# Decoder phases: attention, expert feed-forward and dynamic convolution on resident activations

A Trainium2 kernel in raw Bass, and a series of changes to it. Each change is traced through the code, then its result is given.

The activations stay in SBUF as `x_all`, 16 tiles of 128 rows, while attention, feed-forward and across-position phases update them in turn. In `ffn_phase` the sync engine loads expert weights into two `wts` buffers. The first pair's high part `whi` is made on ScalarE and later pairs' on GPSIMD, GPSIMD forms the remainder `wlo`, and TensorE sums three products per block. Each of four expert pairs is worked through in eight units (two experts, four column chunks of 512), with VectorE gating each result and GPSIMD adding it into `acc`. Counting semaphores order the engines; several are pre-incremented so that `past(i, u)` gives the count that a finished unit leaves, and `phase_semaphores` clears them when the phase ends.

## The inputs

The reference program's inputs, by name, type and shape:

~~~text
x: float32 [8, 256, 128]
ctx_1024: float32 [8, 256, 128]
L0_attn_Wq: float32 [128, 128]
L0_attn_Wk: float32 [128, 8]
L0_attn_Wv: float32 [128, 8]
L0_attn_Wo: float32 [128, 128]
L0_xattn_Wq: float32 [128, 128]
L0_xattn_bq: float32 [128]
L0_xattn_Wk: float32 [128, 128]
L0_xattn_bk: float32 [128]
L0_xattn_Wv: float32 [128, 128]
L0_xattn_bv: float32 [128]
L0_xattn_Wo: float32 [128, 128]
L0_xattn_bo: float32 [128]
L0_ffn_router_w: float32 [8, 128]
L0_ffn_w1: float32 [8, 512, 128]
L0_ffn_b1: float32 [8, 512]
L0_ffn_w2: float32 [8, 128, 512]
L0_ffn_b2: float32 [8, 128]
L1_attn_in_proj_w: float32 [384, 128]
L1_attn_in_proj_b: float32 [384]
L1_attn_out_proj_w: float32 [128, 256]
L1_attn_out_proj_b: float32 [128]
L1_attn_dyn_w: float32 [240, 128]
L1_attn_dyn_b: float32 [240]
L1_xattn_w_q: float32 [128, 128]
L1_xattn_w_kv: float32 [128, 256]
L1_xattn_w_proj: float32 [128, 128]
L1_xattn_w_rel: float32 [1, 16]
L1_ffn_scale: float32 [128]
L1_ffn_centroids: float32 [8, 128]
L1_ffn_up_w: float32 [8, 128, 512]
L1_ffn_down_w: float32 [8, 256, 128]
~~~

## The kernel

This version passes the check below. Parts that the changes do not touch are left out, as marked.

~~~python
from contextlib import ExitStack, contextmanager
import concourse.bass as bass
from concourse import mybir
F32 = mybir.dt.float32
BF16 = mybir.dt.bfloat16
F32R = mybir.dt.float32r
I32 = mybir.dt.int32
ALU = mybir.AluOpType
ACT = mybir.ActivationFunctionType
AX = mybir.AxisListType
P = 128
B, S, D = 8, 256, 128
H, HD = 16, 8
TILES = B * S // P
HALVES = S // P
LN_EPS = 1e-5
RMS_EPS = 1e-6
SCALE = HD ** -0.5
RSQRT_SEED = 1597463007.0
QUAD = 4
NQUAD = H // QUAD
SLOTS = 6
ROWS_QK = SLOTS * HD
ROW_REL = ROWS_QK
ROWS_MAX = 96
ROW_M = 96
ROWS_ALL = 98
VW = HD + 1
VCOLS = H * VW + 32
STACKS = 3
VBUFS = 4
SBANKS = 3
@contextmanager
def phase_semaphores(nc, name):
    taken = []
    def sem(nm):
        taken.append(nc.alloc_semaphore(f"{name}_{nm}"))
        return taken[-1]
# ... lines 39 to 41 left out
        def _(pool):
            nc.clear_and_free_semaphores(taken)
# ... lines 44 to 58 left out
NEWTON_STEPS = 14
SCORES_LAG = 6
TICK = (
# ... lines 62 to 95 left out
def attention_phase(nc, name, x_all, ident, layers, ctxT, scratch, stackQ, stackK, Vp):
    n = B * len(layers)
    with ExitStack() as ctx:
        def sb(nm, shape, dt):
            return ctx.enter_context(nc.sbuf_tensor(f"{name}_{nm}", shape, dt))
        def ps(nm, shape):
            return ctx.enter_context(nc.psum_tensor(f"{name}_{nm}", shape, F32))
# ... lines 103 to 124 left out
        W = []
# ... lines 126 to 181 left out
        STEPS = attention_steps(n)
# ... lines 183 to 202 left out
        def _(sp):
# ... lines 204 to 239 left out
            for kind, v, k in STEPS:
                if kind == "read_qk":
# ... lines 242 to 245 left out
                    for qk, groups in ((0, ((0, 1, 3), (1, 1, 2), (2, 1, 1))), (1, ((0, 3, 1), (0, 2, 1), (0, 1, 1)))):
                        slot = 0
                        for part, many, times in groups:
                            src = parts[:, part:part + many, qk, :]
                            if times > 1:
                                src = parts[:, part:part + 1, qk, :].to_broadcast([P, times, S])
                            m = many * times
                            sp.dma_start(scratch[v % 2, qk, slot:slot + m].rearrange("s p q -> p s q"), src)\
# ... lines 254 to 263 left out
        def _(pool):
            if rel is not None:
                pool.iota(pos[:, :], [[1, S]], base=0, channel_multiplier=0,
                          allow_small_or_imprecise_dtypes=True).then_inc(s_rel, 1)
            b1 = B * biased[0] if biased else 0
            for kind, v, k in STEPS:
                if kind == "stat":
                    lo, m = stat_tiles(v)
                    pool.wait_ge(s_stat, stats(v))
                    if v >= B:
                        pool.wait_ge(s_norm, v - B + 1)
                    newton_rsqrt(pool, s_newton, NEWTON_STEPS * (stats(v) - 1), mv[:, lo:lo + m, 1], 1.0, LN_EPS,
                                 rstd[:, lo:lo + m], [t[:, 0:m] for t in nt])
                elif kind == "read_qk":
                    pool.wait_ge(s_qk, v + 1)
                    if v >= 1:
                        pool.wait_ge(s_spill, 96 * v)
                    pool.tensor_tensor(parts[:, 1, :, :], qk32[:, :, :], parts[:, 0, :, :], ALU.subtract).then_inc(s_part, 1)
                    pool.tensor_tensor(r32[:, :, :], qk32[:, :, :], parts[:, 0, :, :], ALU.subtract).then_inc(s_part, 1)
                    pool.wait_ge(s_part, 2 * v + 2)
                    pool.tensor_tensor(parts[:, 2, :, :], r32[:, :, :], parts[:, 1, :, :], ALU.subtract).then_inc(s_parts, 1)
                    if v // B in biased:
                        xt = x_all[:, 2 * (v % B):2 * (v % B) + 2, :]
                        bo = W[v // B]["bo"][:, :, :].to_broadcast([P, HALVES, D])
                        if v == b1:
                            pool.wait_ge(s_bo, 1)
                        pool.wait_ge(s_norm, v + 1)
                        pool.tensor_tensor(xt, xt, bo, ALU.add).then_inc(s_xbias, 1)
        @block.scalar
# ... lines 293 to 347 left out
        def _(dve):
            if rel is not None:
# ... lines 350 to 361 left out
                step(dve.tensor_tensor(wparts[:, 2, :], wr1[:, :], wparts[:, 1, :], ALU.subtract))
                step(dve.tensor_copy(relrow[:, 0:3, :], wparts[:, :, :].to_broadcast([H, 3, S])))
                step(dve.tensor_scalar(relrow[:, 3, :], pos[:, :], -1.0, None, ALU.mult))
                step(dve.tensor_copy(relrow[:, 4, :], pos[:, :]))
            for kind, v, k in STEPS:
# ... lines 367 to 381 left out
                elif kind == "norm":
# ... lines 383 to 386 left out
                    for c in range(HALVES):
                        j = HALVES * (v % B) + c
                        ins = dve.tensor_scalar(xn[:, c, :], xt[:, c, :], mv[:, j, 0:1], rstd[:, j:j + 1],
                                                ALU.subtract, ALU.mult)
                    ins.then_inc(s_norm, 1)
                elif kind == "max":
                    m = H * v + k
# ... lines 394 to 405 left out
                elif kind == "read_fin":
# ... lines 407 to 415 left out
                    dve.tensor_tensor(on[:, :, k * 64:(k + 1) * 64].rearrange("p q (h d) -> p q h d", d=HD),
                                      grouped[:, :, :, 0:HD], rec[:, :, :, :].to_broadcast([P, HALVES, 8, HD]),
                                      ALU.mult).then_inc(s_on, 1)
                elif kind == "read_out":
# ... lines 420 to 424 left out
        def _(pe):
# ... lines 426 to 431 left out
            for kind, v, k in STEPS:
                p = v % 2
                if kind == "xnt":
                    pe.wait_ge(s_norm, v + 1)
                    if v >= 3:
                        pe.wait_ge(s_mlo, v - 2)
                    elif v >= 1:
                        pe.wait_ge(s_xnT, v)
                    for c in range(HALVES):
                        ins = pe.transpose(miscA[:, c * P:(c + 1) * P], xn[:, c, :], ident[:, :])
                    ins.then_inc(s_xnT_mm, 1)
                elif kind == "qk":
# ... lines 444 to 534 left out
def attention_buffers(nc):
    with ExitStack() as ctx:
        def sb(nm, shape, dt):
            return ctx.enter_context(nc.sbuf_tensor(nm, shape, dt))
# ... lines 539 to 553 left out
CHUNKS = 4
CT = TILES // CHUNKS
CN = CT * P
E = 8
class Norm:
    def __init__(self, sb, ps, sem):
        self.bn = sb("bn", [P, TILES, 6], F32)
        self.mv = sb("mv", [P, TILES, 2], F32)
        self.nt = [sb(f"nt{i}", [P, TILES - CT], F32) for i in range(2)]
        self.rstd = sb("rstd", [P, TILES], F32)
        self.xnT = sb("xnT", [P, TILES * P], F32)
# ... lines 565 to 567 left out
        self.s_newton = sem("s_newton")
        self.s_norm = sem("s_norm")
        self.s_turn = sem("s_turn")
        self.s_xnT = sem("s_xnT")
def norm_stats(dve, n, x_all):
    for c in range(CHUNKS):
        for i in range(CT * c, CT * c + CT):
            dve.bn_stats(n.bn[:, i, :], x_all[:, i, :]).then_inc(n.s_bn, 1)
        dve.wait_ge(n.s_bn, CT * (c + 1))
        for i in range(CT * c, CT * c + CT):
            ins = dve.bn_aggr(n.mv[:, i, :], n.bn[:, i, :])
        ins.then_inc(n.s_stat, 1)
def norm_rstd(pool, n, base=0, src=None, ready=None, gain=1.0, eps=LN_EPS, out=None):
    out = n.rstd if out is None else out
    for g, (lo, hi) in enumerate(((0, CT), (CT, TILES))):
        if ready is None:
            pool.wait_ge(n.s_stat, hi // CT)
        else:
            ready(hi)
# ... lines 587 to 589 left out
def rstd_steps(c, base=0):
    return base + NEWTON_STEPS * min(c + 1, 2)
def norm_turn(pe, n, c, src, ident):
    pe.wait_ge(n.s_norm, c + 1)
    if c >= 2:
        pe.wait_ge(n.s_xnT, c - 1)
    for i in range(CT):
        ins = pe.transpose(n.turnP[c % 2][:, i * P:(i + 1) * P], src(i), ident[:, :])
    ins.then_inc(n.s_turn, 1)
def norm_copy(act, n, c):
    act.wait_ge(n.s_turn, c + 1)
    act.activation(n.xnT[:, c * CN:(c + 1) * CN], n.turnP[c % 2][:, :], ACT.Copy).then_inc(n.s_xnT, 1)
def ffn_phase(nc, name, x_all, ident, gated, experts, router, rms_scale, gate_scratch):
    n_up = 4
    n_down = 2 if gated else 4
    w_cols = experts.shape[2]
    M_COLS = (n_up + n_down) * P
    with ExitStack() as ctx:
        def sb(nm, shape, dt=F32):
            return ctx.enter_context(nc.sbuf_tensor(f"{name}_{nm}", shape, dt))
        def ps(nm, shape):
            return ctx.enter_context(nc.psum_tensor(f"{name}_{nm}", shape, F32))
        sem = ctx.enter_context(phase_semaphores(nc, name))
        n = Norm(sb, ps, sem)
        acc = sb("acc", [P, TILES * P])
        xn = acc[:, :].rearrange("p (t d) -> p t d", d=D)
        xhi = sb("xhi", [P, TILES * P], F32R)
        xlo = sb("xlo", [P, TILES * P], F32R)
        rT = sb("rT", [P, E])
        iota = sb("iota", [P, 1, E])
        lg = sb("lg", [P, TILES, E])
        lg2 = sb("lg2", [P, TILES, E])
        t8 = sb("t8", [P, TILES, E])
        first = sb("first", [P, TILES, E])
        second = sb("second", [P, TILES, E])
        gates = sb("gates", [P, TILES, E])
        best = sb("best", [P, TILES, 1])
        at = sb("at", [P, TILES, 1])
        best2 = sb("best2", [P, TILES, 1])
        g1 = sb("g1", [P, TILES, 1])
        g2 = sb("g2", [P, TILES, 1])
        gT = sb("gT", [P, P])
        gb = [sb(f"gb{i}", [P, TILES, P]) for i in range(2)]
        wts = [sb(f"wts{i}", [P, w_cols]) for i in range(2)]
        whi = [sb(f"whi{i}", [P, M_COLS], F32R) for i in range(2)]
        wlo = [sb(f"wlo{i}", [P, M_COLS], F32R) for i in range(2)]
        one = sb("one", [P, 1])
        bias = [sb(f"bias{i}", [P, n_up + 1]) for i in range(2)]
        h32 = [sb(f"h32{i}", [P, CN]) for i in range(2)]
        hhi = [sb(f"hhi{i}", [P, n_down, CN], F32R) for i in range(2)]
        hlo = [sb(f"hlo{i}", [P, n_down, CN], F32R) for i in range(2)]
        sg = [sb(f"sg{i}", [P, CN]) for i in range(2)] if gated else None
        y = [sb(f"y{i}", [P, CN]) for i in range(2)]
        if gated:
            xs = [sb(f"xs{i}", [P, CT, D]) for i in range(2)]
            sq = sb("sq", [P, D])
            ms = sb("ms", [P, TILES])
            rms = sb("rms", [P, TILES])
            nx = sb("nx", [P, TILES, 1])
            scale_b = sb("scale_b", [P, D])
            rT2 = sb("rT2", [P, E])
            ones = sb("ones", [P, P])
        hP = [ps(f"hP{i}", [P, CN]) for i in range(n_up)]
        yP = [ps(f"yP{i}", [P, CN]) for i in range(2)]
        routeP = yP[0]
        nyP = yP[1]
        s_in = sem("s_in")
        s_setup = sem("s_setup")
        s_sq = sem("s_sq")
        s_ms = sem("s_ms")
        s_xh = sem("s_xh")
        s_skip = sem("s_skip")
        s_rT2 = sem("s_rT2")
        s_logit = sem("s_logit")
        s_route = sem("s_route")
        s_ed = sem("s_ed")
        s_spill = sem("s_spill")
        s_gb = [sem("s_gb0"), sem("s_gb1")]
        s_wts = [sem("s_wts0"), sem("s_wts1")]
        s_whi0 = sem("s_whi0")
        s_whi = sem("s_whi")
        s_split = [sem("s_split0"), sem("s_split1")]
        s_xlo = sem("s_xlo")
        s_gates = sem("s_gates")
        s_gT_mm = sem("s_gT_mm")
        s_gT = sem("s_gT")
        s_clear = sem("s_clear")
        s_up = sem("s_up")
        s_sg = sem("s_sg")
        s_h = sem("s_h")
        s_hi = sem("s_hi")
        s_lo = sem("s_lo")
        s_down = sem("s_down")
        s_y = sem("s_y")
        s_acc = sem("s_acc")
        s_back = sem("s_back")
        s_x = sem("s_x")
        U = 2 * CHUNKS
        PAIRS = E // 2
        def past(i, u, k=0, per_unit=1):
            return i * (U * per_unit) + (u + 2) * per_unit + k + 1
        block = ctx.enter_context(nc.Block())
        @block.sync
        def _(sp):
            sp.dma_start(rT[:, :], router).then_inc(s_in, 16)
            if gated:
                sp.dma_start(scale_b[:, :], rms_scale.partition_broadcast(P)).then_inc(s_in, 16)
            for e in range(2):
                sp.dma_start(wts[e][:, :], experts[e]).then_inc(s_wts[e], 16)
            sp.wait_ge(s_gT, 1)
            sp.dma_start(gate_scratch, gT[:, :]).then_inc(s_spill, 16)
            sp.wait_ge(s_spill, 16)
            by_expert = gate_scratch.rearrange("(t e) p -> e t p", e=E)
            for e in range(2):
                sp.dma_start(gb[e][:, :, :], by_expert[e].partition_broadcast(P)).then_inc(s_gb[e], 16)
            with sp.Fori(0, PAIRS - 1) as i:
                for e in range(2):
                    sp.wait_ge(s_split[e], i + 1)
                    sp.dma_start(wts[e][:, :], experts[bass.ds(i * 2 + 2 + e, 1), :, :].rearrange("o p n -> p (o n)"))\
                        .then_inc(s_wts[e], 16)
                for e in range(2):
                    sp.wait_ge(s_y, past(i, CHUNKS * e + CHUNKS - 1))
                    sp.dma_start(gb[e][:, :, :], by_expert[bass.ds(i * 2 + 2 + e, 1), :, :]
                                 .rearrange("o t p -> (o t) p").partition_broadcast(P)).then_inc(s_gb[e], 16)
        @block.gpsimd
        def _(pool):
            pool.sem_inc(s_acc, 2)
            pool.memset(one[:, :], 1.0)
            pool.iota(iota[:, 0, :], [[1, E]], base=0, channel_multiplier=0,
                      allow_small_or_imprecise_dtypes=True).then_inc(s_setup, 1)
            if gated:
                pool.memset(ones[:, :], 1.0).then_inc(s_setup, 1)
            norm_rstd(pool, n)
            def columns(part):
                return slice(0, n_up * P) if part == 0 else slice(n_up * P, M_COLS)
            def split(e, part, k):
                cols = columns(part)
                one_b = one[:, :].to_broadcast([P, cols.stop - cols.start])
                pool.tensor_tensor(whi[e][:, cols], wts[e][:, cols], one_b, ALU.mult).then_inc(s_whi, 1)
                pool.wait_ge(s_whi, k)
                finish(e, part)
            def finish(e, part):
                cols = columns(part)
                ins = pool.tensor_tensor(wlo[e][:, cols], wts[e][:, cols], whi[e][:, cols].bitcast(F32), ALU.subtract)
                if part == 1 and not gated:
                    ins = pool.tensor_copy(bias[e][:, :], wts[e][:, M_COLS:w_cols])
                if part == 1:
                    ins.then_inc(s_split[e], 1)
            if gated:
                pool.tensor_tensor(ms[:, :], n.mv[:, :, 1], n.rstd[:, :], ALU.mult).then_inc(s_ms, 1)
                pool.wait_ge(s_ms, 1)
                pool.tensor_tensor(ms[:, :], ms[:, :], n.rstd[:, :], ALU.mult).then_inc(s_ms, 1)
                norm_rstd(pool, n, base=2 * NEWTON_STEPS, src=ms, ready=lambda tiles: pool.wait_ge(s_ms, 2),
                          eps=RMS_EPS, out=rms)
            for e in range(2):
                pool.wait_ge(s_wts[e], 16)
                pool.wait_ge(s_whi0, e + 1)
                for part in range(2):
                    finish(e, part)
            if gated:
                for c in range(CHUNKS):
                    xt = x_all[:, CT * c:CT * c + CT, :]
                    pool.wait_ge(s_xh, c + 1)
                    pool.tensor_tensor(xt, xt, xn[:, CT * c:CT * c + CT, :], ALU.add).then_inc(s_skip, 1)
                pool.wait_ge(s_skip, CHUNKS)
                pool.wait_ge(n.s_norm, CHUNKS)
            pool.wait_ge(n.s_turn, CHUNKS)
            pool.memset(acc[:, :], 0.0).then_inc(s_clear, 1)
            pool.wait_ge(s_clear, 1)
            def add_up(i, u):
                cols = slice((u % CHUNKS) * CN, (u % CHUNKS + 1) * CN)
                pool.wait_ge(s_y, past(i, u))
                pool.wait_ge(s_acc, past(i, u - 2))
                pool.tensor_tensor(acc[:, cols], acc[:, cols], y[u % 2][:, :], ALU.add).then_inc(s_acc, 1)
            add_up(0, 0)
            add_up(0, 1)
            with pool.Fori(0, PAIRS - 1) as i:
                for u in range(2, U + 2):
                    add_up(i, u)
                    e, part = divmod(u - CHUNKS, CHUNKS)
                    if u >= CHUNKS and part < 2:
                        if part == 0:
                            pool.wait_ge(s_wts[e], i * 16 + 32)
                            pool.wait_ge(s_down, past(i, CHUNKS * e + CHUNKS - 1))
                            pool.wait_ge(s_y, past(i, CHUNKS * e + CHUNKS - 1))
                        split(e, part, i * 4 + 1 + 2 * e + part)
            for u in range(2, U):
                add_up(PAIRS - 1, u)
        @block.scalar
        def _(act):
            act.sem_inc(s_hi, 2 * n_down)
            if gated:
                act.sem_inc(s_sg, 2 * n_down)
            for e in range(2):
                act.wait_ge(s_wts[e], 16)
                act.activation(whi[e][:, :], wts[e][:, 0:M_COLS], ACT.Copy).then_inc(s_whi0, 1)
            def turned(c):
                cols = slice(c * CN, (c + 1) * CN)
                act.wait_ge(n.s_turn, c + 1)
                act.activation(n.xnT[:, cols], n.turnP[c % 2][:, :], ACT.Copy)
                act.activation(xhi[:, cols], n.turnP[c % 2][:, :], ACT.Copy).then_inc(n.s_xnT, 1)
            if gated:
                for c in range(CHUNKS):
                    act.wait_ge(n.s_norm, c + 1)
                    for i in range(CT * c, CT * c + CT):
                        if i:
                            act.wait_ge(s_sq, i)
                        act.activation(sq[:, :], xs[c % 2][:, i % CT, :], ACT.Square, accum_out=nx[:, i, :]).then_inc(s_sq, 1)
                    turned(c)
                act.wait_ge(s_in, 32)
                act.activation(rT2[:, :], rT[:, :], ACT.Square).then_inc(s_rT2, 1)
            else:
                for c in range(CHUNKS):
                    turned(c)
            def unit(i, u):
                if gated:
                    for k in range(n_down):
                        act.wait_ge(s_up, i * (U * n_up) + u * n_up + 2 * k + 1)
                        act.wait_ge(s_h, past(i, u - 1, k, n_down))
                        act.activation(sg[k][:, :], hP[2 * k][:, :], ACT.Silu).then_inc(s_sg, 1)
                for k in range(n_down):
                    if gated:
                        act.wait_ge(s_h, past(i, u, k, n_down))
                    else:
                        e = u // CHUNKS
                        act.wait_ge(s_up, i * (U * n_up) + u * n_up + k + 1)
                        act.wait_ge(s_lo, past(i, u, k - 2, n_down))
                        act.activation(h32[k % 2][:, :], hP[k][:, :], ACT.Gelu, bias=bias[e][:, k:k + 1])
                    if k == 0:
                        act.wait_ge(s_down, past(i, u - 2))
                    if gated:
                        act.activation(hhi[u % 2][:, k, :], h32[k % 2][:, :], ACT.Copy).then_inc(s_hi, 1)
                    else:
                        act.activation(hhi[u % 2][:, k, :], hP[k][:, :], ACT.Gelu, bias=bias[e][:, k:k + 1])\
                            .then_inc(s_hi, 1)
            unit(0, 0)
            if not gated:
                act.wait_ge(s_route, ROUTE_TWO)
                act.activation(g2[:, :, :], best2[:, :, :], ACT.Exp).then_inc(s_ed, 1)
            for u in range(1, U):
                unit(0, u)
            with act.Fori(1, PAIRS) as i:
                for u in range(U):
                    unit(i, u)
        @block.vector
        def _(dve):
            dve.sem_inc(s_lo, 2 * n_down)
            dve.sem_inc(s_y, 2)
            if gated:
                dve.sem_inc(s_h, 2 * n_down)
            norm_stats(dve, n, x_all)
            for c in range(CHUNKS):
                dve.wait_ge(n.s_newton, rstd_steps(c))
                dve.wait_ge(n.s_stat, c + 1)
                for i in range(CT * c, CT * c + CT):
                    ins = dve.tensor_scalar(xn[:, i, :], x_all[:, i, :], n.mv[:, i, 0:1], n.rstd[:, i:i + 1],
                                            ALU.subtract, ALU.mult)
                ins.then_inc(s_xh if gated else n.s_norm, 1)
            if gated:
                dve.wait_ge(s_in, 32)
                for c in range(CHUNKS):
                    dve.wait_ge(n.s_newton, rstd_steps(c, 2 * NEWTON_STEPS))
                    dve.wait_ge(s_xh, c + 1)
                    if c >= 2:
                        dve.wait_ge(n.s_turn, c - 1)
                        dve.wait_ge(s_sq, CT * (c - 1))
                    for i in range(CT * c, CT * c + CT):
                        ins = dve.scalar_tensor_tensor(out=xs[c % 2][:, i % CT, :], in0=xn[:, i, :], scalar=rms[:, i:i + 1],
                                                       in1=scale_b[:, :], op0=ALU.mult, op1=ALU.mult)
                    ins.then_inc(n.s_norm, 1)
            def route():
                k = 0
# ... lines 862 to 866 left out
                full = [P, TILES, E]
                io = iota[:, :, :].to_broadcast(full)
                def first_of(values, extreme, reduce, onehot):
                    step(dve.tensor_reduce(extreme[:, :, :], values[:, :, :], AX.X, reduce))
                    step(dve.tensor_tensor(t8[:, :, :], values[:, :, :], extreme[:, :, :].to_broadcast(full), ALU.is_equal))
                    step(dve.scalar_tensor_tensor(out=t8[:, :, :], in0=t8[:, :, :], scalar=-float(E), in1=io,
                                                  op0=ALU.mult, op1=ALU.add))
                    step(dve.tensor_reduce(at[:, :, :], t8[:, :, :], AX.X, ALU.min))
                    step(dve.tensor_scalar(at[:, :, :], at[:, :, :], float(E), None, ALU.add))
                    ins = dve.tensor_tensor(onehot[:, :, :], io, at[:, :, :].to_broadcast(full), ALU.is_equal)
                    if onehot is gates:
                        ins.then_inc(s_gates, 1)
# ... lines 879 to 882 left out
                if gated:
                    dve.wait_ge(s_sq, TILES)
                    step(dve.tensor_copy(lg2[:, 0, :], nyP[:, 0:E]))
                    step(dve.tensor_tensor(t8[:, :, :], lg2[:, 0:1, :].to_broadcast(full), nx[:, :, :].to_broadcast(full), ALU.add))
                    step(dve.scalar_tensor_tensor(out=lg[:, :, :], in0=routeP[:, 0:P].rearrange("p (t e) -> p t e", e=E), scalar=-2.0,
                                                  in1=t8[:, :, :], op0=ALU.mult, op1=ALU.add))
                    first_of(lg, best, ALU.min, gates)
                else:
# ... lines 891 to 900 left out
                    step(dve.tensor_tensor(g2[:, :, :], g2[:, :, :], g1[:, :, :], ALU.mult))
                    step(dve.tensor_tensor(first[:, :, :], first[:, :, :], g1[:, :, :].to_broadcast(full), ALU.mult))
                    step(dve.tensor_tensor(second[:, :, :], second[:, :, :], g2[:, :, :].to_broadcast(full), ALU.mult))
                    dve.tensor_tensor(gates[:, :, :], first[:, :, :], second[:, :, :], ALU.add).then_inc(s_gates, 1)
            def cut(i, u):
# ... lines 906 to 915 left out
            def combine(i, u):
                e, c = divmod(u % U, CHUNKS)
                if u >= 0 and c == 0:
                    dve.wait_ge(s_gb[e], i * 16 + 16)
                gate = gb[e][:, CT * c:CT * c + CT, :].rearrange("p t q -> p (t q)")
                dve.wait_ge(s_down, past(i, u))
                dve.wait_ge(s_acc, past(i, u - 2))
# ... lines 923 to 927 left out
            for c in range(CHUNKS):
                cols = slice(c * CN, (c + 1) * CN)
                dve.wait_ge(n.s_xnT, c + 1)
                dve.tensor_tensor(xlo[:, cols], n.xnT[:, cols], xhi[:, cols].bitcast(F32), ALU.subtract).then_inc(s_xlo, 1)
            cut(0, 0)
            route()
# ... lines 934 to 943 left out
            for c in range(CHUNKS):
                dve.wait_ge(s_back, c + 1)
                if gated:
                    dve.wait_ge(s_skip, c + 1)
                xt = x_all[:, CT * c:CT * c + CT, :]
                dve.tensor_tensor(xt, hP[c][:, :].rearrange("p (t d) -> p t d", d=D), xt, ALU.add).then_inc(s_x, 1)
        @block.tensor
        def _(pe):
            pe.sem_inc(s_down, 2)
            def product(dst, e, blk, hi, lo, start, stop):
                cols = slice(blk * P, (blk + 1) * P)
                pe.matmul(dst, whi[e][:, cols], hi, start=start, stop=False)
                pe.matmul(dst, whi[e][:, cols], lo, start=False, stop=False)
                return pe.matmul(dst, wlo[e][:, cols], hi, start=False, stop=stop)
            def up(i, u):
                e, c = divmod(u % U, CHUNKS)
                cols = slice(c * CN, (c + 1) * CN)
                if c == 0:
                    pe.wait_ge(s_split[e], i + u // U + 1)
                for k in range(n_up):
                    if gated:
                        blk = (2 if k % 2 == 0 else 0) + k // 2
                        pe.wait_ge(s_sg if k % 2 == 0 else s_h, past(i, u - 1, k // 2, n_down))
                    else:
                        blk = k
                        pe.wait_ge(s_hi, past(i, u - 1, k, n_down))
                    product(hP[k][:, :], e, blk, xhi[:, cols], xlo[:, cols], True, True).then_inc(s_up, 1)
            def down(i, u):
                pe.wait_ge(s_y, past(i, u - 2))
                for k in range(n_down):
                    pe.wait_ge(s_lo, past(i, u, k, n_down))
                    ins = product(yP[u % 2][:, :], u // CHUNKS, n_up + k, hhi[u % 2][:, k, :], hlo[u % 2][:, k, :],
                                  k == 0, k == n_down - 1)
                ins.then_inc(s_down, 1)
            src = (lambda c, i: xs[c % 2][:, i, :]) if gated else (lambda c, i: xn[:, CT * c + i, :])
            for c in range(CHUNKS):
                norm_turn(pe, n, c, lambda i: src(c, i), ident)
            pe.wait_ge(n.s_xnT, CHUNKS)
            pe.wait_ge(s_xlo, CHUNKS)
            up(0, 0)
            pe.wait_ge(s_in, 32 if gated else 16)
            if gated:
                pe.wait_ge(s_rT2, 1)
                pe.wait_ge(s_setup, 2)
                pe.matmul(nyP[:, 0:E], ones[:, :], rT2[:, :], start=True, stop=True)
            for i in range(TILES):
                ins = pe.matmul(routeP[:, i * E:(i + 1) * E], n.xnT[:, i * P:(i + 1) * P], rT[:, :], start=True, stop=True)
            ins.then_inc(s_logit, 1)
            pe.wait_ge(s_gates, 1)
            pe.transpose(n.turnP[0][:, 0:P], gates[:, :, :].rearrange("p t e -> p (t e)"), ident[:, :]).then_inc(s_gT_mm, 1)
            with pe.Fori(0, PAIRS - 1) as i:
                for u in range(U):
                    up(i, u + 1)
                    down(i, u)
            for u in range(U - 1):
                up(PAIRS - 1, u + 1)
                down(PAIRS - 1, u)
            down(PAIRS - 1, U - 1)
            pe.wait_ge(s_acc, E * CHUNKS + 2)
            for c in range(CHUNKS):
                for i in range(CT):
                    j = CT * c + i
                    ins = pe.transpose(hP[c][:, i * P:(i + 1) * P], acc[:, j * P:(j + 1) * P], ident[:, :])
                ins.then_inc(s_back, 1)
ROUTE_TWO = 15
T = B
TAPS = 15
def across_phase(nc, name, x_all, ident, w_in, b_in, w_dyn, b_dyn, w_out, b_out):
    with ExitStack() as ctx:
        def sb(nm, shape, dt=F32):
            return ctx.enter_context(nc.sbuf_tensor(f"{name}_{nm}", shape, dt))
        def ps(nm, shape):
            return ctx.enter_context(nc.psum_tensor(f"{name}_{nm}", shape, F32))
        sem = ctx.enter_context(phase_semaphores(nc, name))
        n = Norm(sb, ps, sem)
        xn = [sb(f"xn{i}", [P, CT, D]) for i in range(2)]
        win = sb("win", [P, 3 * D])
        bin_b = sb("bin_b", [P, 3 * D])
# ... lines 1022 to 1070 left out
        HT = T // 2
# ... lines 1072 to 1075 left out
        def _(sp):
            sp.dma_start(win[:, :], w_in).then_inc(s_w, 16)
            sp.dma_start(bin_b[:, :], b_in.partition_broadcast(P)).then_inc(s_w, 16)
            sp.dma_start(wdyn[:, :], w_dyn).then_inc(s_w, 16)
            sp.dma_start(bdyn_b[:, :], b_dyn.partition_broadcast(P)).then_inc(s_w, 16)
            sp.dma_start(wout[:, :, :], w_out.rearrange("(c k) n -> k c n", k=P)).then_inc(s_w, 16)
            sp.dma_start(bout_b[:, 0, :], b_out.partition_broadcast(P)).then_inc(s_w, 16)
        @block.gpsimd
        def _(pool):
            norm_rstd(pool, n)
            pool.wait_ge(s_w, 96)
            pool.wait_ge(n.s_norm, CHUNKS)
            pool.tensor_tensor(x_all[:, :, :], x_all[:, :, :], bout_b[:, :, :].to_broadcast([P, TILES, D]), ALU.add)\
                .then_inc(s_xb, 1)
            for half in range(HALVES):
                pool.wait_ge(s_taps, half + 1)
                tap = taps[half][:, :, :].rearrange("p (t h) k -> p t h k", h=H)
                for t in range(T):
                    m = half * T + t
                    if m >= 2:
                        pool.wait_ge(s_conv, m - 1)
                    w = tap[:, t, :, T - 1 - t:2 * T - 1 - t].rearrange("p h (s o) -> p s h o", o=1)
                    pool.tensor_tensor(cproduct[m % 2][:, :, :].rearrange("p s (h d) -> p s h d", d=HD),
                                       qkv[half][:, :, 2 * D:].rearrange("p s (h d) -> p s h d", d=HD),
                                       w.to_broadcast([P, T, H, HD]), ALU.mult).then_inc(s_cprod, 1)
        @block.scalar
        def _(act):
            for c in range(CHUNKS):
                norm_copy(act, n, c)
            for half in range(HALVES):
                for t in range(T):
                    m = half * T + t
                    act.wait_ge(s_vT_mm, m + 1)
                    if m >= 2:
                        act.wait_ge(s_dyn_mm, m - 1)
                    act.activation(vT[m % 2][:, :], turnP[:, 0, :], ACT.Copy).then_inc(s_vT, 1)
                act.wait_ge(s_tmax, 2 * half + 2)
                tap = taps[half][:, :, :].rearrange("p a b -> p (a b)")
                act.activation(tap, tap, ACT.Exp).then_inc(s_texp, 1)
            for half in range(HALVES):
                act.wait_ge(s_amax, 2 * half + 2)
                flat = score[:, :, :, :].rearrange("p a b c -> p (a b c)")
                act.activation(flat, flat, ACT.Exp, scale=SCALE).then_inc(s_aexp, 1)
                for t in range(T):
                    m = half * T + t
                    act.wait_ge(s_cat_mm, m + 1)
                    if m >= 2:
                        act.wait_ge(s_out_mm, m - 1)
                    act.activation(catT[m % 2][:, :, :], turnP[:, :, :], ACT.Copy).then_inc(s_cat, 1)
        @block.vector
        def _(dve):
            norm_stats(dve, n, x_all)
            for c in range(CHUNKS):
                dve.wait_ge(n.s_newton, rstd_steps(c))
                dve.wait_ge(n.s_stat, c + 1)
                if c >= 2:
                    dve.wait_ge(n.s_turn, c - 1)
                for i in range(CT):
                    j = CT * c + i
                    ins = dve.tensor_scalar(xn[c % 2][:, i, :], x_all[:, j, :], n.mv[:, j, 0:1], n.rstd[:, j:j + 1],
                                            ALU.subtract, ALU.mult)
                ins.then_inc(n.s_norm, 1)
            dve.wait_ge(s_w, 96)
            def project(half):
# ... lines 1140 to 1150 left out
            def tap_max(half):
# ... lines 1152 to 1156 left out
                dve.tensor_tensor(taps[half][:, :, :], taps[half][:, :, :],
                                  tstat[:, :, :].to_broadcast([P, T * H, TAPS]), ALU.subtract).then_inc(s_tmax, 1)
            def tap_sum(half):
                dve.wait_ge(s_texp, half + 1)
# ... lines 1161 to 1164 left out
            def scores(half):
                if half:
                    dve.wait_ge(s_weigh, T * half)
                for t in range(T):
# ... lines 1169 to 1171 left out
                    if half and t < 2:
                        dve.wait_ge(s_att, T * half)
                    q = qkv[half][:, t:t + 1, 0:D].to_broadcast([P, T, D])
                    dve.tensor_tensor(product[t % 2][:, :, :], q, qkv[half][:, :, D:2 * D], ALU.mult).then_inc(s_prod, 1)
                    dve.wait_ge(s_prod, m + 1)
# ... lines 1177 to 1194 left out
            def weigh(half):
                for t in range(T):
# ... lines 1197 to 1202 left out
                    dve.tensor_tensor(product[t % 2][:, :, :].rearrange("p s (h d) -> p s h d", d=HD),
                                      qkv[half][:, :, 2 * D:].rearrange("p s (h d) -> p s h d", d=HD),
                                      w.to_broadcast([P, T, H, HD]), ALU.mult).then_inc(s_weigh, 1)
                    if t == HT:
                        normalise(half, 0)
                normalise(half, 1)
            def normalise(half, j):
                g = 2 * half + j
                ts = slice(HT * j, HT * (j + 1))
                for c, (done, src, r, ready, out) in enumerate((
# ... lines 1213 to 1217 left out
                    dve.tensor_tensor(cat[:, ts, c, :].rearrange("p t (h d) -> p t h d", d=HD),
                                      src[:, :, :].rearrange("p t (h d) -> p t h d", d=HD),
                                      r[:, ts, :, :].to_broadcast([P, HT, H, HD]), ALU.mult).then_inc(out, 1)
            def residual(half):
                for t in range(T):
# ... lines 1223 to 1243 left out
        def _(pe):
            for c in range(CHUNKS):
                norm_turn(pe, n, c, lambda i: xn[c % 2][:, i, :], ident)
            pe.wait_ge(s_w, 96)
            pe.wait_ge(n.s_xnT, CHUNKS)
            def into(m):
                half, t = divmod(m, T)
                at = (HALVES * t + half) * P
                if m >= 2:
                    pe.wait_ge(s_qkv, m - 1)
                pe.matmul(inP[m % 2][:, :], n.xnT[:, at:at + P], win[:, :], start=True, stop=True).then_inc(s_in_mm, 1)
            into(0)
            for m in range(HALVES * T):
                half, t = divmod(m, T)
                if m + 1 < HALVES * T:
                    into(m + 1)
                pe.wait_ge(s_qkv, m + 1)
                if m:
                    pe.wait_ge(s_vT, m)
                pe.transpose(turnP[:, 0, :], qkv[half][:, t, 2 * D:], ident[:, :]).then_inc(s_vT_mm, 1)
                pe.wait_ge(s_vT, m + 1)
                if m >= 2:
                    pe.wait_ge(s_dyn, m - 1)
                pe.matmul(outD(m), vT[m % 2][:, :], wdyn[:, :], start=True, stop=True).then_inc(s_dyn_mm, 1)
            pe.wait_ge(s_dyn, HALVES * T)
            def add_up(dst, product, ready, m, done):
                pe.wait_ge(ready, m + 1)
                for s in range(T):
                    ins = pe.matmul(dst[:, m % HT, :], ident[:, :], product[:, s, :], start=(s == 0), stop=(s == T - 1))
                ins.then_inc(done, 1)
            for half in range(HALVES):
                for t in range(T):
                    m = half * T + t
                    if m % HT == 0 and m:
                        pe.wait_ge(s_attn, m // HT)
                        pe.wait_ge(s_convn, m // HT)
                    add_up(attP, product[t % 2], s_weigh, m, s_att)
                    add_up(convP, cproduct[m % 2], s_cprod, m, s_conv)
                for t in range(T):
                    m = half * T + t
                    pe.wait_ge(s_attn, 2 * half + t // HT + 1)
                    pe.wait_ge(s_convn, 2 * half + t // HT + 1)
                    if m:
                        pe.wait_ge(s_cat, m)
                    for c in range(2):
                        ins = pe.transpose(turnP[:, c, :], cat[:, t, c, :], ident[:, :])
                    ins.then_inc(s_cat_mm, 1)
                    pe.wait_ge(s_cat, m + 1)
                    if m:
                        pe.wait_ge(s_x, m)
                    for c in range(2):
                        ins = pe.matmul(outP[:, :], catT[m % 2][:, c, :], wout[:, c, :], start=(c == 0), stop=(c == 1))
                    ins.then_inc(s_out_mm, 1)
def build_decoder(nc, a, out):
    with ExitStack() as ctx:
        def sb(name, shape, dt=F32):
            return ctx.enter_context(nc.sbuf_tensor(name, shape, dt))
        x_all = sb("x_all", [P, TILES, D])
        ident = sb("ident", [P, P])
        part_scratch = nc.dram_tensor("part_scratch", [2, 2, SLOTS, P, S], BF16, kind="Internal").ap()
        rel_scratch = nc.dram_tensor("rel_scratch", [2, 6, H, S], BF16, kind="Internal").ap()
        gate_scratch = nc.dram_tensor("gate_scratch", [TILES * E, P], F32, kind="Internal").ap()
        s_in = ctx.enter_context(nc.semaphore("s_in"))
        s_ident = ctx.enter_context(nc.semaphore("s_ident"))
        s_out = ctx.enter_context(nc.semaphore("s_out"))
        s_zeros = ctx.enter_context(nc.semaphore("s_zeros"))
        s_ones = ctx.enter_context(nc.semaphore("s_ones"))
        stackQ, stackK, Vp = ctx.enter_context(attention_buffers(nc))
        with ExitStack() as kv:
            ctxT = kv.enter_context(nc.sbuf_tensor("ctxT_sb", [P, B * S], F32))
            with nc.Block() as block:
                @block.sync
                def _(sp):
                    sp.dma_start(x_all[:, :, :], a["x"].rearrange("(t p) d -> p t d", p=P)).then_inc(s_in, 16)
                    sp.dma_start(ctxT[:, :], a["ctxT"]).then_inc(s_in, 16)
                    sp.wait_ge(s_in, 32)
                @block.vector
                def _(dve):
                    clear_stacks(dve, stackQ, stackK, s_zeros)
                @block.gpsimd
                def _(pool):
                    pool.memset(ident[:, :], 0.0).then_inc(s_ident, 1)
                    pool.wait_ge(s_ident, 1)
                    pool.affine_select(out=ident[:, :], in_=ident[:, :], compare_op=ALU.not_equal, fill=1.0,
                                       base=0, pattern=[[-1, P]], channel_multiplier=1).then_inc(s_ident, 1)
                    pool.wait_ge(s_ident, 2)
                    set_ones(pool, stackK, Vp, s_ones)
# ... lines 1331 to 1338 left out
        with ExitStack() as kv:
            ctxT = kv.enter_context(nc.sbuf_tensor("ctxT_sb1", [P, B * S], F32))
            with nc.Block() as block:
                @block.sync
                def _(sp):
                    sp.dma_start(ctxT[:, :], a["ctxT"]).then_inc(s_in, 16)
                    sp.wait_ge(s_in, 48)
# ... lines 1346 to 1351 left out
            def _(sp):
                sp.dma_start(out.rearrange("(t p) d -> p t d", p=P), x_all[:, :, :]).then_inc(s_out, 16)
                sp.wait_ge(s_out, 16)
def kernel(**inputs):
# ... lines 1356 to 1359 left out
    def by_dim(w):
        return w.reshape(-1, H, HD).transpose(0, 2, 1).reshape(-1, D)
# ... lines 1362 to 1365 left out
    arrays = {
        "x": i["x"].reshape(-1, D), "ctxT": i["ctx_1024"].reshape(-1, D).T,
        "shared_wq": by_dim(i["L0_attn_Wq"]), "shared_wk": by_dim(np.tile(i["L0_attn_Wk"], (1, H))),
# ... lines 1369 to 1386 left out
    aps = {k: nc.dram_tensor(k, v.shape, mybir.dt.from_np(v.dtype), kind="ExternalInput").ap() for k, v in arrays.items()}
    out = nc.dram_tensor("out", (B * S, D), F32, kind="ExternalOutput").ap()
# ... lines 1389 to 1392 left out
~~~

## The check

Each version is built for the chip and then run in the instruction-level simulator with its race detector on. The run must end, and the outputs must be finite and agree with the reference within bounds. A version can fail by a data race (a PSUM bank conflict among them), a semaphore race, a deadlock, NaN or inf, wrong values, a read of memory that it has not written, or a refusal by the build. The simulator fills memory that was never written with NaN and refuses most reads of bytes that still belong to an earlier tile.

## Change 1, to the kernel above

~~~diff
--- before.py
+++ after.py
@@ -724,8 +724,7 @@
                 return slice(0, n_up * P) if part == 0 else slice(n_up * P, M_COLS)
             def split(e, part, k):
                 cols = columns(part)
-                one_b = one[:, :].to_broadcast([P, cols.stop - cols.start])
-                pool.tensor_tensor(whi[e][:, cols], wts[e][:, cols], one_b, ALU.mult).then_inc(s_whi, 1)
+                pool.tensor_copy(whi[e][:, cols], wts[e][:, cols]).then_inc(s_whi, 1)
                 pool.wait_ge(s_whi, k)
                 finish(e, part)
             def finish(e, part):
~~~

In `split`, the product of `wts[e]` with the broadcast `one` that fills `whi[e]` becomes a `tensor_copy` on the same engine, with the same increment of `s_whi`. Two things are to be checked: whether the copy into the F32R `whi[e]` leaves the high part that `wlo[e]` and the matmuls need, and whether `s_whi` still reaches `k` before `finish` reads `whi[e]`.

`whi[e]` is `F32R` and `wts[e]` is `F32`. The Trainium skill's "GPSIMD Engine Reference" says that ordinary elementwise work is computed in fp32, and a product with 1.0 leaves an fp32 value unchanged. The high part therefore came from the write into an `F32R` destination, and the copy keeps source, destination and columns. The first pair of experts already gets its high part from a plain copy, `act.activation(whi[e][:, :], wts[e][:, 0:M_COLS], ACT.Copy)`. `finish` subtracts the `whi[e]` actually stored, so `wlo[e]` takes up what the copy dropped, and `product` still has both parts.

Within a trip `split` runs at u = 4, 5, 8 and 9, as (e, part) = (0,0), (0,1), (1,0), (1,1). The argument `i * 4 + 1 + 2 * e + part` is then 1, 2, 3, 4 in trip 0 and ends at 12 in trip 2. Each copy adds 1, so `pool.wait_ge(s_whi, k)` passes once that very copy has completed, and only then does `finish` read `whi[e]`.

Verdict: it passes the check.

Result: the version passed the check.

## Change 2, on top of change 1

~~~diff
--- before.py
+++ after.py
@@ -633,7 +633,6 @@
         wts = [sb(f"wts{i}", [P, w_cols]) for i in range(2)]
         whi = [sb(f"whi{i}", [P, M_COLS], F32R) for i in range(2)]
         wlo = [sb(f"wlo{i}", [P, M_COLS], F32R) for i in range(2)]
-        one = sb("one", [P, 1])
         bias = [sb(f"bias{i}", [P, n_up + 1]) for i in range(2)]
         h32 = [sb(f"h32{i}", [P, CN]) for i in range(2)]
         hhi = [sb(f"hhi{i}", [P, n_down, CN], F32R) for i in range(2)]
@@ -668,6 +667,7 @@
         s_wts = [sem("s_wts0"), sem("s_wts1")]
         s_whi0 = sem("s_whi0")
         s_whi = sem("s_whi")
+        s_wlo = sem("s_wlo")
         s_split = [sem("s_split0"), sem("s_split1")]
         s_xlo = sem("s_xlo")
         s_gates = sem("s_gates")
@@ -714,7 +714,6 @@
         @block.gpsimd
         def _(pool):
             pool.sem_inc(s_acc, 2)
-            pool.memset(one[:, :], 1.0)
             pool.iota(iota[:, 0, :], [[1, E]], base=0, channel_multiplier=0,
                       allow_small_or_imprecise_dtypes=True).then_inc(s_setup, 1)
             if gated:
@@ -731,9 +730,9 @@
                 cols = columns(part)
                 ins = pool.tensor_tensor(wlo[e][:, cols], wts[e][:, cols], whi[e][:, cols].bitcast(F32), ALU.subtract)
                 if part == 1 and not gated:
+                    ins.then_inc(s_wlo, 1)
                     ins = pool.tensor_copy(bias[e][:, :], wts[e][:, M_COLS:w_cols])
-                if part == 1:
-                    ins.then_inc(s_split[e], 1)
+                ins.then_inc(s_split[e] if part == 1 else s_wlo, 1)
             if gated:
                 pool.tensor_tensor(ms[:, :], n.mv[:, :, 1], n.rstd[:, :], ALU.mult).then_inc(s_ms, 1)
                 pool.wait_ge(s_ms, 1)
~~~

The buffer `one` and its memset are removed, and `finish` now increments a new semaphore, `s_wlo`, on the `wlo` subtractions that do not increment `s_split`. Two things are to be checked: whether `s_split[e]` still covers all writes of `wlo[e]` and `bias[e]` before their readers start, and whether all increments of `s_wlo`, which nothing waits on, land before `phase_semaphores` clears it.

In `finish`, part 1 ends with the increment of `s_split[e]`: on the `wlo` subtraction when gated, on the `bias[e]` copy otherwise. Part 0 runs ahead of it on Pool. The Trainium skill's "GPSIMD Engine Reference" has each core start an instruction after finishing its share of the previous one, and an instruction complete when all eight cores have. So that increment follows every write of `wlo[e]` and `bias[e]`. It still comes once per pass, matching TensorE's `pe.wait_ge(s_split[e], i + u // U + 1)`; ScalarE reads `bias[e]` only behind `s_up`.

`s_wlo` gains 1 per gated pass and 2 per ungated pass, over eight passes: 8 or 16. The last pass is in trip 2. After it Pool issues `add_up(3, 2)`, which raises `s_acc` to 29, and `add_up(3, 4)` waits for that 29. Pool thus passes a wait that stands behind the last `s_wlo` increment. The Block is entered after `phase_semaphores`, so it closes first and Pool's clear comes later.

Verdict: it passes the check.

Result: the version passed the check.

## Change 3, to the kernel above

~~~diff
--- before.py
+++ after.py
@@ -714,7 +714,6 @@
         @block.gpsimd
         def _(pool):
             pool.sem_inc(s_acc, 2)
-            pool.memset(one[:, :], 1.0)
             pool.iota(iota[:, 0, :], [[1, E]], base=0, channel_multiplier=0,
                       allow_small_or_imprecise_dtypes=True).then_inc(s_setup, 1)
             if gated:
~~~

The Pool memset that fills `one` with 1.0 is removed, while the buffer and the code of `split` stay. Two things are to be checked: whether `s_setup` still reaches the count that its waiters expect, and whether every element of `one` that `split` reads through `one_b` has been written before that read.

The increments of `s_setup` sit on the `iota` instruction and, when gated, on `pool.memset(ones[:, :], 1.0)`. The deleted memset of `one` carried none. The count is still 1 in the ungated phase and 2 in the gated one, where `pe.wait_ge(s_setup, 2)` needs 2. This place holds.

`split` builds `one_b` from `one[:, :]`, broadcast to [128, 512] for part 0, and Pool reads it as the second input of `pool.tensor_tensor(whi[e][:, cols], wts[e][:, cols], one_b, ALU.mult)`. The deleted line gave those 128 elements their 1.0. The Pool program, printed whole, now goes from `pool.sem_inc(s_acc, 2)` to the `iota` and never writes `one`.

The four `finish` calls ahead of the loop read only `wts` and `whi`. Trip 0 reaches `split(0, 0, 1)` at u = 4 behind waits on `s_y`, `s_acc`, `s_wts` and `s_down`, none of which stands for a write of `one`. The multiplication then reads an allocated buffer holding no written element, and `whi[0]` would be built from it.

Verdict: it reads memory that it has not written, or goes out of bounds.

Result: the version read memory that it had not written, or went out of bounds.

~~~text
RuntimeError: Attempt to read data for sbuf tensor ffn0_one (id: 84) accessed memory that's uninitialized
~~~

## Change 4, on top of change 2

~~~diff
--- before.py
+++ after.py
@@ -770,6 +770,7 @@
                             pool.wait_ge(s_wts[e], i * 16 + 32)
                             pool.wait_ge(s_down, past(i, CHUNKS * e + CHUNKS - 1))
                             pool.wait_ge(s_y, past(i, CHUNKS * e + CHUNKS - 1))
+                            pool.wait_ge(s_wlo, 2)
                         split(e, part, i * 4 + 1 + 2 * e + part)
             for u in range(2, U):
                 add_up(PAIRS - 1, u)
~~~

Pool gets a wait for `s_wlo` to reach 2, placed in the `Fori` loop ahead of the `split` of each expert's first part. Two things are to be checked: whether the `finish` calls ahead of the loop bring `s_wlo` to 2 in both the gated and the ungated phase, and whether all later increments of `s_wlo` land before `phase_semaphores` clears it.

Ahead of the loop Pool runs `finish(e, part)` for e = 0, 1 and part = 0, 1. In the version it starts from, the gated phase adds 1 to `s_wlo` per expert, on the part 0 subtraction, which makes 2. The ungated phase adds 1 on each of the two subtractions, which makes 4. Right ahead of these subtractions Pool waits for `s_wts[e]` at 16, from the first loads, and `s_whi0` at e + 1, from ScalarE's opening copies; neither depends on the loop. Both phases therefore reach 2, and since the count only grows, the constant wait holds in all three trips.

The six passes in the loop bring `s_wlo` to 8 or 16. The last is issued in trip 2, ahead of `add_up(3, 2)`, whose completion makes `s_acc` 29. The Trainium skill's "GPSIMD Engine Reference" has each core work through instructions in order, so that completion implies the earlier subtraction's. `add_up(3, 4)` waits for 29 on Pool, and the clear is Pool code behind the closed Block.

Verdict: it passes the check.

Result: the version passed the check.

## Change 5, to the kernel above

~~~diff
--- before.py
+++ after.py
@@ -790,10 +790,15 @@
                 act.activation(xhi[:, cols], n.turnP[c % 2][:, :], ACT.Copy).then_inc(n.s_xnT, 1)
             if gated:
                 for c in range(CHUNKS):
-                    act.wait_ge(n.s_norm, c + 1)
+                    act.wait_ge(s_xh, c + 1)
                     for i in range(CT * c, CT * c + CT):
                         if i:
                             act.wait_ge(s_sq, i)
+                        act.activation(sq[:, :], xn[:, i, :], ACT.Square, accum_out=ms[:, i:i + 1]).then_inc(s_sq, 1)
+                for c in range(CHUNKS):
+                    act.wait_ge(n.s_norm, c + 1)
+                    for i in range(CT * c, CT * c + CT):
+                        act.wait_ge(s_sq, TILES + i)
                         act.activation(sq[:, :], xs[c % 2][:, i % CT, :], ACT.Square, accum_out=nx[:, i, :]).then_inc(s_sq, 1)
                     turned(c)
                 act.wait_ge(s_in, 32)
~~~

In the gated phase, ScalarE first squares each tile of `xn` with its sum written to `ms`, incrementing `s_sq`, and then squares `xs` into `nx` as before. Two things are to be checked: whether VectorE's waits on `s_sq` still guarantee that the `xs` and `nx` work they guard is done, and whether ScalarE's writes of `ms` are ordered against Pool's accesses to `ms`.

`TILES` is 16 and `CT` is 4. `s_sq` now counts 1 to 16 in the pass over `xn` and 17 to 32 in the pass over `xs`. VectorE's `dve.wait_ge(s_sq, CT * (c - 1))` asks for 4 and 8, and the wait in `route` asks for 16, so all are met by squares of `xn`. They no longer guard ScalarE's reads of `xs` or its writes of `nx`. That is a fault, but chunk 2 also waits for `s_newton` at 56, and those steps start only behind `s_ms` at 2, after both Pool products on `ms`.

The second place is met first. ScalarE's first write of `ms[:, i:i + 1]`, with i = 0, waits for `s_xh` at 1, which VectorE allows at `s_newton` 14. Pool writes all 16 columns of `ms` in `pool.tensor_tensor(ms[:, :], n.mv[:, :, 1], n.rstd[:, :], ALU.mult)`, right after `norm_rstd(pool, n)`. That helper is not passed `s_sq`, and Pool's own code waits on nothing from ScalarE there. The two writes of column 0 have no order.

Verdict: it fails with a data race.

Result: the version failed with a data race.

~~~text
RaceCondition: Single-core race (core 0)
WRITE(ffn1_ms) without proper synchronization with prior op WRITE(ffn1_ms) which is Activation instruction #879, but this WRITE is only synchronized with Activation instructions through #876.
Prior Instruction I-11332 : ACT Activation wait:S[ffn1_s_xh]>=1 out=[dt.float32@ffn1_sq_set:[[128, 128], [1, 128]], dt.float32@ffn1_ms_set:[[16, 128], [1, 1]]] in=[dt.float32@ffn1_acc_set:[[2048, 128], [1, 128]], 0, 1, 0] func=ActivationFunctionType.Square  update:S[ffn1_s_sq]++1
Current Instruction I-11132 :  PL TensorTensor wait:S[ffn1_s_newton]>=28 out=[dt.float32@ffn1_ms_set:[[16, 128], [1, 16]]] in=[dt.float32@ffn1_mv_set+1:[[32, 128], [2, 16]], dt.float32@ffn1_rstd_set:[[16, 128], [1, 16]]] op=AluOpType.mult  update:S[ffn1_s_ms]++1
~~~
